# A change to a kernel

A Trainium2 kernel in raw Bass. Each change is traced through the code before it is run; then its result is given, and at the end why.

## The inputs

The reference program's inputs, by name, type and shape:

~~~text
x: float32 [2, 1024, 256]
ctx_1024: float32 [2, 77, 256]
L0_attn_Wq: float32 [256, 1024]
L0_attn_Wk: float32 [256, 1024]
L0_attn_Wv: float32 [256, 1024]
L0_attn_Wo: float32 [1024, 256]
L0_attn_W_feat: float32 [64, 128]
L0_xattn_Wq: float32 [256, 256]
L0_xattn_Wk: float32 [256, 256]
L0_xattn_Wv: float32 [256, 256]
L0_xattn_lambda_q1: float32 [8]
L0_xattn_lambda_q2: float32 [8]
L0_xattn_lambda_k1: float32 [8]
L0_xattn_lambda_k2: float32 [8]
L0_ffn_gate_w: float32 [16, 256]
L0_ffn_e_bias: float32 [16]
L0_ffn_gate_proj: float32 [16, 128, 256]
L0_ffn_up_proj: float32 [16, 128, 256]
L0_ffn_down_proj: float32 [16, 256, 128]
L0_ffn_shared_gate_w: float32 [128, 256]
L0_ffn_shared_up_w: float32 [128, 256]
L0_ffn_shared_down_w: float32 [256, 128]
~~~

## The kernel

This version passes the check below. Parts that the changes do not touch are left out, as marked.

~~~python
from contextlib import ExitStack
import numpy as np
import concourse.bass as bass
from concourse import mybir
ALU = mybir.AluOpType
ACT = mybir.ActivationFunctionType
AX = mybir.AxisListType
F32 = mybir.dt.float32
F16 = mybir.dt.float16
I32 = mybir.dt.int32
P = 128
B, S, D = 2, 1024, 256
CTX = 77
H, HD, NF = 16, 64, 128
PAIRS = H // 2
XHALVES, XD = 32, 8
XV = 16
NE, INTER, NGROUP, PER_GROUP, TOPK_GROUP, TOPK = 16, 128, 4, 4, 2, 4
# ... lines 19 to 22 left out
W_SCALE = 64.0
TB = 512
NT = TB // P
NBLK = B * S // TB
BLK_PER_BATCH = S // TB
KD = D // P
V1 = HD + 1
GH = 4
NG = XHALVES // GH
GN = GH * CTX
GC = 3
CHUNKS = NG * GC
# ... lines 35 to 42 left out
GROUPS = ((0, 1, 2), (3,))
NGRP = len(GROUPS)
GROUP_OF = {b: g for g, blocks in enumerate(GROUPS) for b in blocks}
TOKENS = [len(blocks) * TB for blocks in GROUPS]
REGION = [t + P for t in TOKENS]
TILES = [2 * -(-(t * TOPK // P + NE - 1) // 2) for t in TOKENS]
PAIRS_OF = [t // 2 for t in TILES]
SPARE = [t - n * TOPK // P for t, n in zip(TILES, TOKENS)]
ROWS = [NE * r + s * P for r, s in zip(REGION, SPARE)]
# ... lines 52 to 60 stand in the diff
        if 0 <= g < NBLK * per:
            jobs.append((kind, g // per, g % per))
# ... lines 63 to 81 left out
def chain_jobs(b, s):
    def several(kind, ns):
        return [(kind, b, n) for n in ns]
    jobs = []
    if s == 4:
# ... lines 87 to 112 stand in the diff
    return jobs
def merged(main, extra):
    out, done = [], 0
    for i, job in enumerate(main):
        out.append(job)
        upto = len(extra) * (i + 1) // len(main)
        out += extra[done:upto]
        done = upto
# ... lines 121 to 128 stand in the diff
def schedule():
    jobs = [("values", 0, n) for n in range(2 * NT)]
    jobs += [("project", 0, 0), ("project", 0, 1), ("context", 0, 0)]
    last = H * NBLK + 4
    for t in range(last):
        extra = []
        for b in range(NBLK):
# ... lines 136 to 139 left out
            if t == H * b + 13:
                extra.append(("load stream", b, 0))
            if t == H * b + 1 + H and b % BLK_PER_BATCH == 0:
                extra.append(("load context", b, 0))
            extra += chain_jobs(b, t - H * (b + 1))
        spare = [(g, i) for g in range(NGRP) for i in range(SPARE[g] // SPARE_STEP)]
        if 0 <= t - H - 2 < len(spare):
            extra.append(("spare", *spare[t - H - 2]))
        jobs += merged(attention_jobs(t), extra)
        if t < EXPERTS + 1:
            jobs.append(("setup", 0, t))
        if t == H * NBLK - 8:
            jobs.append(("experts", 0, 0))
        if t == H * NBLK - 1:
# ... lines 154 to 201 stand in the diff
        return (kind, b, n // 2)
# ... lines 203 to 205 left out
           "shared up", "shared down", "prefix", "tile turn", "tile up", "tile turn back", "tile down")
class Signal:
    def __init__(self, sem, per, unit):
        self.sem, self.per, self.unit = sem, per, unit
    def __call__(self, block, n):
        return self.sem, (block * self.per + n) * self.unit
def decoder_layer(nc, x, xT, ctxT, wq, wk, wv, wo, wfeat, xwqT, xwkT, xwvT, lam_q1, lam_q2, lam_k1,
                  lam_k2, gate_wT, e_bias, ffn_w, out):
    with ExitStack() as stack:
        def sb(name, shape, dt=F32):
            return stack.enter_context(nc.sbuf_tensor(name, shape, dt))
        def signal(name, per=1, unit=1):
            return Signal(stack.enter_context(nc.semaphore(name)), per, unit)
# ... lines 219 to 228 left out
        ident = sb("ident", [P, P])
# ... lines 230 to 233 left out
        before_g = sb("before_g", [P, NGROUP, NGROUP], F16)
        count_i = sb("count_i", [P, max(TILES)], I32)
# ... lines 236 to 242 stand in the diff
        lam_sum = sb("lam_sum", [P, 2])
        lam_exp = sb("lam_exp", [P, 2])
        coef = sb("coef", [P, 2 * XV // 2, 1])
# ... lines 246 to 252 stand in the diff
        square = sb("square", [P, 2, TB])
        low_parts = sb("low_parts", [P, 2, 2, TB], F16)
        attn_mem = sb("attn_mem", [P, NT * H * V1 + 4 * TB + 2 * TB + 2 * NT * NF + 3 * NT * P])
        at = [0]
        def carve(mem, pos, cols):
            pos[0] += cols
            return mem[:, pos[0] - cols:pos[0]]
# ... lines 260 to 265 left out
        run = sb("run", [P, 2, NT - 1, V1])
# ... lines 267 to 279 left out
        x_mem = sb("x_mem", [P, 1024])
# ... lines 281 to 309 left out
        e_rank = sb("e_rank", [P, NT, NE])
        chosen = sb("chosen", [P, NT, NE])
# ... lines 312 to 328 stand in the diff
        upto = sb("upto", [P, NE])
        gap_of = sb("gap_of", [P, NE])
        passed_n = ge
        row_f = gd
        expert_i = sb("expert_i", [P, sum(TILES)], I32)
# ... lines 334 to 340 left out
        yT_stage = yT_mem[:, :].bitcast(F32)
# ... lines 342 to 356 left out
        d_high = w_qkv[:, NE * GU:NE * FW].rearrange("p (e c) -> p e c", e=NE)
# ... lines 358 to 371 stand in the diff
        turn = 0
        early = True
        for kind, b, n in SCHEDULE:
# ... lines 375 to 387 left out
        up_scr = nc.dram_tensor("up_split", [2, P, NE, GU], F16, kind="Internal").ap()
        down_scr = nc.dram_tensor("down_split", [2, P, NE, D], F16, kind="Internal").ap()
# ... lines 390 to 397 stand in the diff
        ctx_loaded = signal("ctx_loaded", 1, 16)
# ... lines 399 to 437 left out
        summed = signal("summed", 2)
# ... lines 439 to 445 stand in the diff
        xg_loaded = [signal(f"xg_loaded{r}", 2, 16) for r in range(XG)]
        t_turned = signal("t_turned"); t_high = signal("t_high"); t_low = signal("t_low")
# ... lines 448 to 457 stand in the diff
                  (wq[0:P, :], w_q[:, 0, 0, :], w_q[:, 1, 0, :], yT_stage[:, 2048:3072]),
                  (wq[P:D, :], w_q[:, 0, 1, :], w_q[:, 1, 1, :], yT_stage[:, 3072:4096]),
# ... lines 460 to 463 left out
        for half in range(2):
            rows = wo.rearrange("(c p) n -> p c n", p=P)[:, 4 * half:4 * half + 4, :]
# ... lines 466 to 480 left out
        def loaded(engine, table, most):
            _, values = nc.values_load_multi_w_load_instructions(
                table, engines=[engine], min_val=0, max_val=most,
                skip_runtime_bounds_check_because="counts of tokens bound the row, a minimum bounds the expert")
            return values
# ... lines 486 to 489 left out
        def pair_id(grp, k):
            return PAIR_BASE[grp] + k
        block = stack.enter_context(nc.Block())
        @block.sync
        def _(sp):
# ... lines 495 to 567 left out
            for kind, b, n in SCHEDULE:
                if kind == "project":
                    sp.wait_ge(*p_sql(b, n + 1))
                    pair = qk[:, n % 2, n // 2 % 2, :, :, :]
                    for head in range(2):
                        sp.dma_start(pair[low_rows[head], head, :, :], low_parts[high_rows[head], n % 2, :, :]
                                     ).then_inc(low_moved[n % 4].sem, 16)
                elif kind == "setup":
                    setup(n)
                elif kind == "spare":
# ... lines 578 to 585 stand in the diff
                    sp.wait_ge(*x_low(b - 1, 1))
                    sp.dma_start(x_stage[:, :, :], xT[:, :, bass.ts(b, TB)]).then_inc(xs_loaded.sem, 16)
                elif kind == "load stream":
                    if b >= 2:
                        sp.wait_ge(*scattered[b - 2](0, NT * TOPK))
# ... lines 591 to 606 left out
                elif kind == "experts":
# ... lines 608 to 612 left out
                    else:
                        sp.wait_ge(*p_done(NBLK - 1, H))
                        sp.dma_start(e_high, up_scr[0]).then_inc(e_loaded.sem, 16)
                        sp.dma_start(d_low, down_scr[1]).then_inc(e_loaded.sem, 16)
                        sp.wait_ge(*kf_done(NBLK - 1, H))
                        sp.dma_start(e_low, up_scr[1]).then_inc(e_loaded.sem, 16)
                elif kind == "ends":
                    sp.wait_ge(*end_ready(0, b + 1))
                    for r in loaded(mybir.EngineType.SP, end_i[0:1, b, :], ROWS[b] - P):
                        sp.dma_start(rows_in[b][bass.ds(r, P), :], zero_row[:, :]).then_inc(ends_zeroed[b].sem, 16)
                elif kind == "rows in":
                    i = pair_id(b, n)
                    if n == 0:
                        for bb in GROUPS[b]:
                            sp.wait_ge(*scattered[bb](0, NT * TOPK))
                        sp.wait_ge(*ends_zeroed[b](0, NE))
                        sp.wait_ge(*spare_zeroed(0, sum(SPARE) // SPARE_STEP))
                    if i == 0:
# ... lines 631 to 637 stand in the diff
                        t = TILE_BASE[b] + 2 * n
                        rows_of = loaded(mybir.EngineType.SP, row_i[0:1, t:t + LOADED], ROWS[b] - P)
# ... lines 640 to 656 stand in the diff
            for r in range(2):
                sp.wait_ge(*out_stored[r](0, NBLK // 2))
        @block.gpsimd
        def _(pool):
            pool.memset(ident[:, :], 0.0).then_inc(consts.sem, 1)
            pool.memset(causal[:, :], 1.0).then_inc(consts.sem, 1)
            pool.memset(before_e[:, :, :], 1.0).then_inc(consts.sem, 1)
            pool.memset(before_g[:, :, :], 1.0).then_inc(consts.sem, 1)
            pool.memset(own_half[:, :], 1.0).then_inc(consts.sem, 1)
            pool.memset(tri[:, :], 1.0).then_inc(consts.sem, 1)
            pool.memset(ones[:, :], 1.0).then_inc(consts.sem, 1)
# ... lines 668 to 674 stand in the diff
            pool.affine_select(out=causal[:, :], in_=causal[:, :], compare_op=ALU.is_ge, fill=0.0, base=0,
                               pattern=[[1, P]], channel_multiplier=-1).then_inc(consts.sem, 1)
            pool.affine_select(out=before_e[:, :, :], in_=before_e[:, :, :], compare_op=ALU.is_gt, fill=0.0, base=0,
                               pattern=[[1, NE], [-1, NE]], channel_multiplier=0).then_inc(consts.sem, 1)
            pool.affine_select(out=before_g[:, :, :], in_=before_g[:, :, :], compare_op=ALU.is_gt, fill=0.0, base=0,
                               pattern=[[1, NGROUP], [-1, NGROUP]], channel_multiplier=0).then_inc(consts.sem, 1)
# ... lines 681 to 693 left out
            for kind, b, n in SCHEDULE:
# ... lines 695 to 715 left out
                elif kind == "dispatch":
                    pool.wait_ge(*slots_ready(b, 1))
# ... lines 718 to 739 stand in the diff
                act.wait_ge(*v_done(b, value_turn(b, n)))
                if b:
                    act.wait_ge(*o_done(b - 1, H // 2 * (n % 2 + 1)))
                act.activation(v1[:, n // 2, H // 2 * (n % 2):H // 2 * (n % 2 + 1), 0:HD],
                               bank_of("values", b, n)[:, :].rearrange("p (h d) -> p h d", d=HD), ACT.Copy,
                               scale=1 / W_SCALE).then_inc(v_kept.sem, 1)
# ... lines 746 to 771 left out
            for kind, b, n in SCHEDULE:
# ... lines 773 to 811 left out
                elif kind == "probs":
# ... lines 813 to 821 left out
                    act.activation(prob_full[:, n % FULL, :], bank[:, :], ACT.Exp,
                                   scale=float(XD) ** -0.5).then_inc(pr_exp.sem, 1)
# ... lines 824 to 832 left out
                elif kind == "shared up" and n == 0:
                    act.wait_ge(*su_done(b, 1))
                    act.wait_ge(*pr_low(b, CHUNKS))
                    act.activation(hid_s, bank[:, :], ACT.Tanh, scale=0.5 / W_SCALE).then_inc(s_tanh.sem, 1)
                elif kind == "shared up":
                    act.wait_ge(*s_hid(b, 1))
                    act.activation(hT_s[:, 0, :], hid_s, ACT.Copy).then_inc(s_high.sem, 1)
# ... lines 840 to 854 stand in the diff
                    act.wait_ge(*t_back(0, i + 1))
                    if i >= 2:
                        act.wait_ge(*t_down(0, i - 1))
                    act.activation(hidT[:, i % 2, 0, :], bank[:, 0:2 * P], ACT.Copy).then_inc(t_hhigh.sem, 1)
# ... lines 859 to 868 stand in the diff
            dve.memset(w_feat_low[:, :, :], 0.0).then_inc(zeros_v.sem, 1)
# ... lines 870 to 876 stand in the diff
                if b >= 2:
                    dve.wait_ge(*v_done(b - 2, 2 * NT))
                    dve.wait_ge(*p_done(b - 2, H))
                dve.tensor_copy(x_split[:, b % 2, 0, :, :], x_stage[:, :, :]).then_inc(x_high.sem, 1)
# ... lines 881 to 888 left out
            def setup(s):
                if s == 0:
# ... lines 891 to 893 left out
                    for b in range(B):
                        v_full = banks[VALUE_BANK][0:CTX, D * b:D * b + D].rearrange("p (h d) -> p h d", d=XV)
                        dve.tensor_copy(v_ext[0:CTX, 0, b, :, 0:XV], v_full).then_inc(v_copied.sem, 1)
# ... lines 897 to 903 stand in the diff
# ... lines 904 to 924 left out
                if s == 2 + LATE_PIECES:
# ... lines 926 to 929 left out
                    dve.tensor_scalar(coef[:, 1:XV:2, 0], lam_sum[:, 0:1].to_broadcast([P, XV // 2]), -LAMBDA_INIT,
                                      None, ALU.add).then_inc(coef_ready.sem, 1)
                if s == 3 + LATE_PIECES:
                    dve.wait_ge(*coef_ready(0, 1))
# ... lines 934 to 940 stand in the diff
                    dve.scalar_tensor_tensor(split_to(e)[:, 1, :], fs_in[:, e % 2, :], W_SCALE,
                                             split_to(e)[:, 0, :], ALU.mult, ALU.subtract).then_inc(fs_low.sem, 1)
            steps = [0]
            def mark(ins):
                steps[0] += 1
                ins.then_inc(dve_step.sem, 1)
            def marked():
                dve.wait_ge(*dve_step(0, steps[0]))
            def link(ins):
                mark(ins)
                marked()
# ... lines 952 to 978 left out
            def routing(b, part):
# ... lines 980 to 1005 left out
                else:
                    link(dve.scalar_tensor_tensor(chosen[:, :, :].rearrange(f), e_rank[:, :, :].rearrange(f), TOPK - 0.5,
                                                  score[:, :, :].rearrange(f), ALU.is_lt, ALU.mult))
                    link(dve.tensor_reduce(w_sum[:, :], chosen[:, :, :], AX.X, ALU.add))
# ... lines 1010 to 1017 stand in the diff
                row = filled[:, grp, :]
                wide = [P, NT, TOPK, NE]
# ... lines 1020 to 1023 left out
# ... lines 1024 to 1033 stand in the diff
                row = filled[:, grp, :]
# ... lines 1035 to 1051 left out
                link(dve.tensor_tensor(passed, passed, gap_of[:, :].unsqueeze(1).to_broadcast([P, n, NE]), ALU.mult))
# ... lines 1053 to 1071 stand in the diff
            dve.wait_ge(*w_high(0, FEAT_PIECE + 1))
            dve.wait_ge(*zeros_v(0, 2))
            for head, rows in enumerate(high_rows):
                last = dve.tensor_tensor(w_feat_low[rows, head, :], pieces[FEAT_PIECE][3][rows, :],
                                         w_feat_high[rows, :], ALU.subtract)
            last.then_inc(w_low.sem, 1)
            for kind, b, n in SCHEDULE:
# ... lines 1079 to 1190 left out
                elif kind == "shared down":
# ... lines 1192 to 1194 left out
                    for k in range(2):
                        c = 2 * n + k
                        last = dve.scalar_tensor_tensor(acc[:, c, :], bank[:, D * k:D * k + D], 1 / W_SCALE,
# ... lines 1198 to 1201 left out
                elif kind == "ends":
                    dve.wait_ge(*px_kept(0, GROUPS[b][-1] + 1))
# ... lines 1204 to 1224 stand in the diff
                    dve.wait_ge(*t_hhigh(0, i + 1))
                    dve.tensor_tensor(hidT[:, i % 2, 1, :], bank[:, 0:2 * P], hidT[:, i % 2, 0, :], ALU.subtract
                                      ).then_inc(t_hlow.sem, 1)
                elif kind == "combine":
                    i = NT * b + n
                    total = acc[:, :, :] if b == NBLK - 1 else sums[b % 2]
# ... lines 1231 to 1245 stand in the diff
        @block.tensor
        def _(pe):
            def three_pass(dst, lhs, rhs, first=True, last=True):
                for n, (i, j) in enumerate(((0, 0), (0, 1), (1, 0))):
                    ins = pe.matmul(dst, lhs(i), rhs(j), start=first and n == 0, stop=last and n == 2)
                return ins
# ... lines 1252 to 1255 left out
            for kind, b, n in SCHEDULE:
                if kind in ON_PSUM:
                    index = BANK[job_bank(kind, b, n)]
# ... lines 1259 to 1287 left out
                elif kind == "project":
# ... lines 1289 to 1296 left out
                    last.then_inc(p_done.sem, 1)
# ... lines 1298 to 1304 stand in the diff
                    last.then_inc(turned_k.sem, 1)
# ... lines 1306 to 1467 left out
                elif kind == "tile up":
# ... lines 1469 to 1479 left out
                    for j in range(2):
# ... lines 1481 to 1487 stand in the diff
                    free[index] = [t_act(0, i + 1), t_hid(0, i + 1)]
                elif kind == "tile turn back":
# ... lines 1490 to 1496 stand in the diff
                    i = pair_id(b, n)
# ... lines 1498 to 1505 left out
def kernel(x, ctx_1024, L0_attn_Wq, L0_attn_Wk, L0_attn_Wv, L0_attn_Wo, L0_attn_W_feat, L0_xattn_Wq, L0_xattn_Wk,
# ... lines 1507 to 1516 left out
    gate = by_rows(with_shared(L0_ffn_shared_gate_w, L0_ffn_gate_proj))
    up = by_rows(with_shared(L0_ffn_shared_up_w, L0_ffn_up_proj))
    gate_up = np.concatenate([gate, up], -1).reshape(EXPERTS, P, GU)
    down = np.swapaxes(with_shared(L0_ffn_shared_down_w, L0_ffn_down_proj), 1, 2)
# ... lines 1521 to 1540 left out
~~~

## The check

Each version is built for the chip and then run in the instruction-level simulator with its race detector on. The run must end, and the outputs must be finite and agree with the reference within bounds. A version can fail by a data race, a semaphore race, a deadlock, NaN or inf, wrong values, a read of memory that it has not written, or a refusal by the build. The simulator fills memory that was never written with NaN and refuses most reads of bytes that still belong to an earlier tile.

## Change 1, to the kernel above

~~~diff
--- before.py
+++ after.py
@@ -52,9 +52,11 @@
 TILE_BASE = [sum(TILES[:g]) for g in range(NGRP)]
 PAIR_BASE = [sum(PAIRS_OF[:g]) for g in range(NGRP)]
 SPARE_STEP = 2
-XG = 3
 LOADED = 16
-YG = 4
+RW = D + 2 * NE
+NOWHERE = TOPK * max(TOKENS)
+XG, YB, YG = 8, 3, 3
+UP, BACK, DOWN = 2, 4, 5
 def attention_jobs(t):
     jobs = []
     def add(kind, g, per):
@@ -87,26 +89,26 @@
         jobs += several("project out", range(NT)) + [("norm1", b, 0)]
     if s == 5:
         jobs += several("turn stream", range(2)) + several("queries", range(KD))
-    if s in (7, 8, 9):
-        jobs += several("scores", {7: range(0, 6), 8: range(6, 19), 9: range(19, 32)}[s])
-    if s == 10:
+    if s in (7, 8):
+        jobs += several("scores", {7: range(0, 14), 8: range(14, 32)}[s])
+    if s == 9:
         jobs += several("turn maxima", [0])
-    if 11 <= s <= 15:
-        for n in range(6 * (s - 11), min(6 * (s - 10), CHUNKS) + 0):
+    if 10 <= s <= 14:
+        for n in range(6 * (s - 10), min(6 * (s - 9), CHUNKS)):
             jobs += [("probs", b, n)]
             if n >= 3:
                 jobs += weighs(b, n - 3)
-        if s == 15:
+        if s == 14:
             jobs += weighs(b, CHUNKS - 1) + [("norm2", b, 0)]
+    if s == 15:
+        jobs += several("turn cross", range(2)) + several("gate", [0])
     if s == 16:
-        jobs += several("turn cross", range(2))
+        jobs += several("route", [0]) + several("shared up", range(2)) + several("route", [1])
     if s == 17:
-        jobs += several("gate", [0]) + several("route", [0]) + several("shared up", range(2)) + several("route", [1])
+        jobs += several("route", [2]) + several("shared down", range(2))
     if s == 18:
-        jobs += several("route", [2]) + several("shared down", range(2))
+        jobs += several("route", [3]) + several("prefix", [0])
     if s == 19:
-        jobs += several("route", [3]) + several("prefix", [0])
-    if s == 20:
         jobs += several("dispatch", [0]) + several("keep", [0])
         if b == GROUPS[GROUP_OF[b]][-1]:
             jobs += [("ends", GROUP_OF[b], 0)]
@@ -121,8 +123,8 @@
     return out + extra[done:]
 def tile_jobs(grp, s):
     n, jobs = PAIRS_OF[grp], []
-    for kind, k in (("rows in", s + 2), ("tile turn", s), ("tile up", s - 1), ("tile turn back", s - 2),
-                    ("tile down", s - 3), ("rows out", s - 3)):
+    for kind, k in (("rows in", s + 2), ("tile turn", s), ("tile up", s - UP), ("tile turn back", s - BACK),
+                    ("tile down", s - DOWN)):
         if 0 <= k < n:
             jobs.append((kind, grp, k))
     return jobs
@@ -154,48 +156,47 @@
             jobs.append(("experts", 0, 1))
     b = NBLK - 1
     chain = []
-    for s in range(4, 21):
+    for s in range(4, 20):
         chain.append(chain_jobs(b, s))
-    jobs += chain_jobs(NBLK - 2, last - H * (NBLK - 1))
+    for s in range(last - H * (NBLK - 1), 20):
+        jobs += chain_jobs(NBLK - 2, s)
     jobs += chain[0] + [("table", 0, 0)] + chain[1]
     gaps = {}
-    scores = [j for part in chain[2:6] for j in part]
+    scores = [j for part in chain[2:5] for j in part]
     for i in range(8):
         gaps[1 + i] = scores[4 * i:4 * i + 4]
-    gaps[9] = chain[6]
-    weigh = [j for part in chain[7:12] for j in part]
+    gaps[9] = chain[5]
+    weigh = [j for part in chain[6:11] for j in part]
     per = -(-len(weigh) // 10)
     for i in range(10):
         gaps[10 + i] = weigh[per * i:per * (i + 1)]
-    for i, part in enumerate(chain[12:]):
+    for i, part in enumerate(chain[11:]):
         gaps[21 + i] = part
-    gaps[27] = [("back", 0, 0), ("table", 1, 0), ("back", 1, 0)]
-    for s in range(-2, PAIRS_OF[0] + 4):
+    gaps[26] = [("table", 1, 0)]
+    for s in range(-2, PAIRS_OF[0] + DOWN + 1):
         jobs += merged(tile_jobs(0, s) or [("none", 0, 0)], gaps.pop(s, []))
     for s in sorted(gaps):
         jobs += gaps[s]
     first = [(bb, c) for bb in GROUPS[0] for c in range(NT)]
-    for s in range(-2, PAIRS_OF[1] + 4):
+    for s in range(-2, PAIRS_OF[1] + DOWN + 1):
         extra = []
         if 0 <= s < len(first):
-            bb, c = first[s]
-            if c == 0:
-                extra.append(("load sum", bb, 0))
-            extra.append(("gather", bb, c))
-        if 1 <= s <= len(first):
-            bb, c = first[s - 1]
+            extra.append(("fetch", *first[s]))
+        if 2 <= s < len(first) + 2:
+            bb, c = first[s - 2]
             extra.append(("combine", bb, c))
             if c == NT - 1:
                 extra.append(("norm3", bb, 0))
+        if 4 <= s < len(first) + 4 and first[s - 4][1] == NT - 1:
+            extra.append(("store", first[s - 4][0], 0))
         jobs += merged(tile_jobs(1, s) or [("none", 0, 0)], extra)
     for bb in GROUPS[-1]:
-        if bb != b:
-            jobs.append(("load sum", bb, 0))
-        for c in range(NT):
-            jobs.append(("gather", bb, c))
-        for c in range(NT):
-            jobs.append(("combine", bb, c))
-        jobs.append(("norm3", bb, 0))
+        for c in range(NT + 1):
+            if c < NT:
+                jobs.append(("fetch", bb, c))
+            if c:
+                jobs.append(("combine", bb, c - 1))
+        jobs += [("norm3", bb, 0), ("store", bb, 0)]
     return jobs
 def job_bank(kind, b, n):
     if kind == "weigh":
@@ -236,7 +237,9 @@
         count = sb("count", [P, max(TILES)])
         start_i = sb("start_i", [P, NGRP, NE], I32)
         start = sb("start", [P, NGRP, NE])
-        zero_row = sb("zero_row", [P, D])
+        zero_row = sb("zero_row", [P, RW])
+        token_i = sb("token_i", [P, NT], I32)
+        token_4 = sb("token_4", [P, NT, 1])
         bias = sb("bias", [P, NE])
         lam_in = sb("lam_in", [P, 4, XD])
         lam_prod = sb("lam_prod", [P, 2, XD])
@@ -246,7 +249,8 @@
         x_stage = sb("x_stage", [P, KD, TB])
         x_split_mem = sb("x_split", [P, 2 * 2 * KD * TB], F16)
         x_split = x_split_mem[:, :].rearrange("p (r a k t) -> p r a k t", r=2, a=2, k=KD)
-        stream = sb("stream", [P, 2, NT, D])
+        row_mem = sb("rows", [P, 2, NT, RW])
+        stream = row_mem[:, :, :, 0:D]
         late_mem = sb("late_mem", [P, 3072])
         qk_mem = sb("qk", [P, 2 * 2 * 2 * 2 * TB], F16)
         qk = qk_mem[:, :].rearrange("p (w r h v t) -> p w r h v t", w=2, r=2, h=2, v=2)
@@ -312,17 +316,13 @@
         w_sum = sb("w_sum", [P, NT])
         w_rec = sb("w_rec", [P, NT])
         w_rec2 = sb("w_rec2", [P, NT, 1])
-        weight = sb("weight", [P, NT, NE])
         mask = sb("mask", [P, NT, NE], F16)
         place = sb("place", [P, NT, NE])
         filled = sb("filled", [P, NGRP, NE])
         one_hot = x_mem[:, 0:256].rearrange("p (c k e) -> p c k e", c=NT, k=TOPK)
         picked = x_mem[:, 256:512].rearrange("p (c k e) -> p c k e", c=NT, k=TOPK)
-        slot_f = sb("slot_f", [P, NBLK, NT * TOPK])
-        past = sb("past", [P, NBLK, NT * TOPK])
-        back_i = sb("back_i", [P, NBLK, NT * TOPK], I32)
+        slot_f = sb("slot_f", [P, NT * TOPK])
         slot_i = sb("slot_i", [P, NBLK, NT * TOPK], I32)
-        wk_of = sb("wk_of", [P, NBLK, NT * TOPK])
         used = sb("used", [P, NE])
         used_i = sb("used_i", [P, NE], I32)
         tiles_f = sb("tiles_f", [P, NE])
@@ -358,14 +358,16 @@
         e_low = qk_mem[:, :].rearrange("p (e c) -> p e c", e=NE)
         d_low = x_split_mem[:, :].rearrange("p (e c) -> p e c", e=NE)
         at = [0]
-        xg = carve(attn_mem, at, XG * 2 * D).rearrange("p (r j c) -> p r j c", r=XG, j=2)
-        xgT = carve(attn_mem, at, 2 * 2 * KD * P).bitcast(F16).rearrange("p (r a t) -> p r a t", r=2, a=2)
-        hid = carve(attn_mem, at, 2 * 2 * P).rearrange("p (r j i) -> p r j i", r=2, j=2)
+        xg = carve(attn_mem, at, XG * 2 * RW).rearrange("p (r j c) -> p r j c", r=XG, j=2)
+        xgT = carve(attn_mem, at, 3 * 2 * KD * P).bitcast(F16).rearrange("p (r a t) -> p r a t", r=3, a=2)
+        hid = carve(attn_mem, at, 3 * 2 * P).rearrange("p (r j i) -> p r j i", r=3, j=2)
         hidT = carve(attn_mem, at, 2 * 2 * P).bitcast(F16).rearrange("p (r a t) -> p r a t", r=2, a=2)
-        yb = carve(attn_mem, at, XG * 2 * D).rearrange("p (r j c) -> p r j c", r=XG, j=2)
-        yg = carve(attn_mem, at, YG * TOPK * D).rearrange("p (r k c) -> p r k c", r=YG, k=TOPK)
-        sums = [x_stage[:, :, :].rearrange("p k t -> p (k t)").rearrange("p (t d) -> p t d", t=NT),
-                square[:, :, :].rearrange("p k t -> p (k t)").rearrange("p (t d) -> p t d", t=NT)]
+        yb = carve(attn_mem, at, YB * 2 * D).rearrange("p (r j c) -> p r j c", r=YB, j=2)
+        dest = sb("dest", [P, YB, 2], I32)
+        yg = [m.rearrange("p (k d) -> p k d", k=TOPK)
+              for m in (x_stage[:, :, :].rearrange("p k t -> p (k t)"), square[:, :, :].rearrange("p k t -> p (k t)"),
+                        low_parts[:, :, :, :].rearrange("p a b t -> p (a b t)").bitcast(F32))]
+        sums = [yT_stage[:, 1024 * r:1024 * r + 1024].rearrange("p (t d) -> p t d", t=NT) for r in range(2)]
         banks = [stack.enter_context(nc.psum_tensor(f"ps{i}", [P, 512], F32)) for i in range(8)]
         KEY_BANK, VALUE_BANK = 6, 7
         BANK = {}
@@ -390,8 +392,8 @@
         xk_scr = nc.dram_tensor("xk_blocks", [B, 96, NG, GN], F16, kind="Internal").ap()
         xv_scr = nc.dram_tensor("xv_blocks", [B, P, NG, GC, 2, GV], F16, kind="Internal").ap()
         sum_scr = nc.dram_tensor("sums", [NBLK, P, NT, D], F32, kind="Internal").ap()
-        rows_in = [nc.dram_tensor(f"rows_in{g}", [ROWS[g], D], F32, kind="Internal").ap() for g in range(NGRP)]
-        rows_out = [nc.dram_tensor(f"rows_out{g}", [TILES[g] * P, D], F32, kind="Internal").ap() for g in range(NGRP)]
+        rows_in = [nc.dram_tensor(f"rows_in{g}", [ROWS[g], RW], F32, kind="Internal").ap() for g in range(NGRP)]
+        rows_out = [nc.dram_tensor(f"rows_out{g}", [NOWHERE + 1, D], F32, kind="Internal").ap() for g in range(NGRP)]
         consts = signal("consts")
         own_ready = signal("own_ready"); v_ones = signal("v_ones"); zeros_v = signal("zeros_v")
         c_loaded = signal("c_loaded", 1, 16)
@@ -439,7 +441,7 @@
         mask_ready = signal("mask_ready"); px_done = signal("px_done"); slots_ready = signal("slots_ready")
         px_kept = signal("px_kept")
         scattered = [signal(f"scattered{b}", NT * TOPK, 16) for b in range(NBLK)]
-        sum_stored = signal("sum_stored", 1, 16); table_ready = signal("table_ready"); end_ready = signal("end_ready"); back_ready = signal("back_ready")
+        sum_stored = signal("sum_stored", 1, 16); table_ready = signal("table_ready"); end_ready = signal("end_ready")
         spare_zeroed = signal("spare_zeroed", 1, 16)
         ends_zeroed = [signal(f"ends_zeroed{g}", 1, 16) for g in range(NGRP)]
         e_loaded = signal("e_loaded", 1, 16)
@@ -448,10 +450,10 @@
         t_up = signal("t_up"); t_tanh = signal("t_tanh"); t_act = signal("t_act"); t_hid = signal("t_hid")
         t_back = signal("t_back"); t_hhigh = signal("t_hhigh"); t_hlow = signal("t_hlow")
         t_down = signal("t_down"); t_kept = signal("t_kept")
-        yb_stored = [signal(f"yb_stored{r}", 1, 16) for r in range(XG)]
-        yg_loaded = [signal(f"yg_loaded{r}", TOPK, 16) for r in range(YG)]
+        yb_sent = [signal(f"yb_sent{r}", 2, 16) for r in range(YB)]
+        yg_loaded = [signal(f"yg_loaded{r}", 1, 16) for r in range(YG)]
         sum_loaded = [signal(f"sum_loaded{r}", 1, 16) for r in range(2)]
-        combined = signal("combined", NT)
+        folded = signal("folded")
         out_stored = [signal(f"out_stored{r}", 1, 16) for r in range(2)]
         pieces = [(wv[0:P, :], w_v[:, 0, 0, :], w_v[:, 1, 0, :], yT_stage[:, 0:1024]),
                   (wv[P:D, :], w_v[:, 0, 1, :], w_v[:, 1, 1, :], yT_stage[:, 1024:2048]),
@@ -578,8 +580,8 @@
                     first = NE * REGION[b] + P * SPARE_STEP * n
                     rows = rows_in[b][first:first + P * SPARE_STEP, :].rearrange("(r p) d -> p r d", p=P)
                     if (b, n) == (0, 0):
-                        sp.wait_ge(*v_ones(0, 5))
-                    sp.dma_start(rows, zero_row[:, :].unsqueeze(1).to_broadcast([P, SPARE_STEP, D])
+                        sp.wait_ge(*v_ones(0, 6))
+                    sp.dma_start(rows, zero_row[:, :].unsqueeze(1).to_broadcast([P, SPARE_STEP, RW])
                                  ).then_inc(spare_zeroed.sem, 16)
                 elif kind == "load x":
                     sp.wait_ge(*x_high(b - 1, 1))
@@ -631,7 +633,7 @@
                         sp.wait_ge(*o_done(NBLK - 1, H))
                         sp.wait_ge(*run_ready(NBLK - 1, H))
                     if i >= XG:
-                        sp.wait_ge(*t_turned(0, i - XG + 1))
+                        sp.wait_ge(*t_kept(0, i - XG + 1))
                     if n == 0:
                         sp.wait_ge(*table_ready(0, b + 1))
                     if 2 * n % LOADED == 0:
@@ -640,17 +642,24 @@
                     for j in range(2):
                         sp.dma_start(xg[:, i % XG, j, :], rows_in[b][bass.ds(rows_of[(2 * n + j) % LOADED], P), :]
                                      ).then_inc(xg_loaded[i % XG].sem, 16)
-                elif kind == "rows out":
-                    i = pair_id(b, n)
-                    sp.wait_ge(*t_kept(0, i + 1))
-                    tiles = rows_out[b][2 * P * n:2 * P * (n + 1), :].rearrange("(j p) d -> p j d", p=P)
-                    sp.dma_start(tiles, yb[:, i % XG, :, :]).then_inc(yb_stored[i % XG].sem, 16)
-                elif kind == "load sum":
-                    if b >= 2:
-                        sp.wait_ge(*out_stored[b % 2](0, b // 2))
-                    sp.wait_ge(*sum_stored(b, 1))
-                    sp.dma_start(sums[b % 2], sum_scr[b]).then_inc(sum_loaded[b % 2].sem, 16)
-                elif kind == "norm3":
+                elif kind == "fetch":
+                    i = NT * b + n
+                    blocks = GROUPS[GROUP_OF[b]]
+                    if (b, n) == (blocks[0], 0):
+                        pairs = PAIR_BASE[GROUP_OF[b]] + len(range(PAIRS_OF[GROUP_OF[b]]))
+                        for r in range(YB):
+                            sp.wait_ge(*yb_sent[r](len(range(r, pairs, YB)), 0))
+                    if i >= YG:
+                        sp.wait_ge(*folded(0, i - YG + 1))
+                    first = TOPK * (TB * blocks.index(b) + P * n)
+                    sp.dma_start(yg[i % YG], rows_out[GROUP_OF[b]][first:first + TOPK * P, :].rearrange(
+                        "(p k) d -> p k d", k=TOPK)).then_inc(yg_loaded[i % YG].sem, 16)
+                    if n == 0 and b < NBLK - 1:
+                        if b >= 2:
+                            sp.wait_ge(*out_stored[b % 2](0, b // 2))
+                        sp.wait_ge(*sum_stored(b, 1))
+                        sp.dma_start(sums[b % 2], sum_scr[b]).then_inc(sum_loaded[b % 2].sem, 16)
+                elif kind == "store":
                     sp.wait_ge(*normed[2](b, NT))
                     done = acc[:, :, :] if b == NBLK - 1 else sums[b % 2]
                     sp.dma_start(out[:, b, :, :], done).then_inc(out_stored[b % 2].sem, 16)
@@ -668,7 +677,8 @@
             pool.iota(count_i[:, :], [[1, max(TILES)]], base=0, channel_multiplier=0).then_inc(consts.sem, 1)
             for g in range(NGRP):
                 pool.iota(start_i[:, g, :], [[REGION[g], NE]], base=0, channel_multiplier=0).then_inc(consts.sem, 1)
-            made = 8 + NGRP
+            pool.iota(token_i[:, :], [[TOPK * P, NT]], base=0, channel_multiplier=TOPK).then_inc(consts.sem, 1)
+            made = 9 + NGRP
             pool.wait_ge(consts.sem, made)
             pool.affine_select(out=ident[:, :], in_=ident[:, :], compare_op=ALU.not_equal, fill=1.0, base=0,
                                pattern=[[-1, P]], channel_multiplier=1).then_inc(consts.sem, 1)
@@ -718,22 +728,14 @@
                     for j in range(NT * TOPK):
                         pool.indirect_dma_start(
                             rows_in[GROUP_OF[b]], bass.IndirectOffsetOnAxis(ap=slot_i[:, b, j:j + 1], axis=0),
-                            stream[:, b % 2, j // TOPK, :], None).then_inc(scattered[b].sem, 16)
-                elif kind == "gather":
-                    i = NT * b + n
-                    if n == 0 and b == GROUPS[GROUP_OF[b]][0]:
-                        upto_pair = PAIR_BASE[GROUP_OF[b]] + PAIRS_OF[GROUP_OF[b]]
-                        pool.wait_ge(*back_ready(0, GROUP_OF[b] + 1))
-                        for r in range(XG):
-                            pool.wait_ge(*yb_stored[r](len(range(r, upto_pair, XG)), 0))
-                    if i >= YG:
-                        pool.wait_ge(*combined(0, i - YG + 1))
-                    for k in range(TOPK):
-                        j = TOPK * n + k
+                            row_mem[:, b % 2, j // TOPK, :], None).then_inc(scattered[b].sem, 16)
+                elif kind == "tile down":
+                    i = pair_id(b, n)
+                    pool.wait_ge(*t_kept(0, i + 1))
+                    for j in range(2):
                         pool.indirect_dma_start(
-                            yg[:, i % YG, k, :], None, rows_out[GROUP_OF[b]],
-                            bass.IndirectOffsetOnAxis(ap=back_i[:, b, j:j + 1], axis=0)
-                        ).then_inc(yg_loaded[i % YG].sem, 16)
+                            rows_out[b], bass.IndirectOffsetOnAxis(ap=dest[:, i % YB, j:j + 1], axis=0),
+                            yb[:, i % YB, j, :], None).then_inc(yb_sent[i % YB].sem, 16)
         @block.scalar
         def _(act):
             def keep_values(b, n):
@@ -840,15 +842,15 @@
                 elif kind == "tile turn":
                     i = pair_id(b, n)
                     act.wait_ge(*t_turned(0, i + 1))
-                    if i >= 2:
-                        act.wait_ge(*t_up(0, i - 1))
-                    act.activation(xgT[:, i % 2, 0, :], bank[:, :], ACT.Copy).then_inc(t_high.sem, 1)
+                    if i >= 3:
+                        act.wait_ge(*t_up(0, i - 2))
+                    act.activation(xgT[:, i % 3, 0, :], bank[:, :], ACT.Copy).then_inc(t_high.sem, 1)
                 elif kind == "tile up":
                     i = pair_id(b, n)
                     act.wait_ge(*t_up(0, i + 1))
-                    if i >= 2:
-                        act.wait_ge(*t_back(0, i - 1))
-                    act.activation(hid[:, i % 2, :, :], bank[:, :].rearrange("p (j c) -> p j c", j=2)[:, :, 0:P],
+                    if i >= 3:
+                        act.wait_ge(*t_back(0, i - 2))
+                    act.activation(hid[:, i % 3, :, :], bank[:, :].rearrange("p (j c) -> p j c", j=2)[:, :, 0:P],
                                    ACT.Tanh, scale=0.5 / W_SCALE).then_inc(t_tanh.sem, 1)
                 elif kind == "tile turn back":
                     i = pair_id(b, n)
@@ -859,10 +861,19 @@
                 elif kind == "tile down":
                     i = pair_id(b, n)
                     act.wait_ge(*t_down(0, i + 1))
-                    if i >= XG:
-                        act.wait_ge(*yb_stored[i % XG](i // XG, 0))
-                    act.activation(yb[:, i % XG, :, :].rearrange("p j c -> p (j c)"), bank[:, :],
-                                   ACT.Copy).then_inc(t_kept.sem, 1)
+                    if 2 * n % LOADED == 0:
+                        t = TILE_BASE[b] + 2 * n
+                        if n == 0:
+                            act.wait_ge(*table_ready(0, b + 1))
+                        experts = loaded(mybir.EngineType.Activation, expert_i[0:1, t:t + LOADED], NE - 1)
+                    if i >= YB:
+                        act.wait_ge(*yb_sent[i % YB](i // YB, 0))
+                    for j in range(2):
+                        e = experts[(2 * n + j) % LOADED]
+                        act.activation(dest[:, i % YB, j:j + 1], xg[:, i % XG, j, bass.ds(e + (D + NE), 1)], ACT.Copy)
+                        last = act.activation(yb[:, i % YB, j, :], bank[:, D * j:D * j + D], ACT.Copy,
+                                              scale=xg[:, i % XG, j, bass.ds(e + D, 1)])
+                    last.then_inc(t_kept.sem, 1)
         @block.vector
         def _(dve):
             dve.memset(xv[:, :, :, :, :], 0.0).then_inc(zeros_v.sem, 1)
@@ -870,7 +881,8 @@
             dve.memset(neg_half[:, :], -0.5).then_inc(v_ones.sem, 1)
             dve.memset(v1[:, :, :, HD:V1], 1.0).then_inc(v_ones.sem, 1)
             dve.memset(coef[:, :, :], 1.0).then_inc(v_ones.sem, 1)
-            dve.memset(zero_row[:, :], 0.0).then_inc(v_ones.sem, 1)
+            dve.memset(zero_row[:, 0:D + NE], 0.0).then_inc(v_ones.sem, 1)
+            dve.memset(zero_row[:, D + NE:RW], float(NOWHERE)).then_inc(v_ones.sem, 1)
             dve.memset(gap_of[:, :], 0.0).then_inc(v_ones.sem, 1)
             def split_x(b):
                 dve.wait_ge(*xs_loaded(b, 1))
@@ -897,7 +909,7 @@
                         dve.wait_ge(*v_copied(0, 2 * b + 3))
                         dve.tensor_tensor(v_ext[0:CTX, 1, b, :, 0:XV], v_full, v_ext[0:CTX, 0, b, :, 0:XV],
                                           ALU.subtract).then_inc(v_copied.sem, 1)
-                    dve.wait_ge(consts.sem, 15 + NGRP)
+                    dve.wait_ge(consts.sem, 16 + NGRP)
                     dve.tensor_reduce(own_row[:, :, 0], own_half[:, :].rearrange("p (q j) -> p j q", j=GH), AX.X,
                                       ALU.add).then_inc(own_ready.sem, 1)
                     dve.wait_ge(*own_ready(0, 1))
@@ -934,7 +946,8 @@
                     dve.tensor_copy(count[:, :], count_i[:, :]).then_inc(coef_ready.sem, 1)
                     dve.tensor_copy(start[:, :, :], start_i[:, :, :]).then_inc(coef_ready.sem, 1)
                     dve.tensor_copy(filled[:, :, :], start_i[:, :, :]).then_inc(coef_ready.sem, 1)
-                    dve.wait_ge(*coef_ready(0, 4))
+                    dve.tensor_copy(token_4[:, :, 0], token_i[:, :]).then_inc(coef_ready.sem, 1)
+                    dve.wait_ge(*coef_ready(0, 5))
                 if 1 <= s <= EXPERTS:
                     e = s - 1
                     dve.wait_ge(*fs_high(0, e + 1))
@@ -1010,8 +1023,11 @@
                     link(dve.tensor_scalar(w_sum[:, :], w_sum[:, :], 1e-20, None, ALU.add))
                     link(dve.reciprocal(w_rec[:, :], w_sum[:, :]))
                     link(dve.tensor_scalar(w_rec2[:, :, 0], w_rec[:, :], SCALING / W_SCALE, None, ALU.mult))
-                    link(dve.tensor_tensor(weight[:, :, :], chosen[:, :, :],
+                    mark(dve.tensor_tensor(row_mem[:, b % 2, :, D:D + NE], chosen[:, :, :],
                                            w_rec2[:, :, :].to_broadcast([P, NT, NE]), ALU.mult))
+                    at_group = TOPK * TB * GROUPS[GROUP_OF[b]].index(b)
+                    mark(dve.scalar_tensor_tensor(row_mem[:, b % 2, :, D + NE:RW], e_rank[:, :, :], float(at_group),
+                                                  token_4[:, :, :].to_broadcast([P, NT, NE]), ALU.add, ALU.add))
             def slots(b):
                 grp = GROUP_OF[b]
                 bank = bank_of("prefix", b, 0)
@@ -1024,10 +1040,8 @@
                 link(dve.tensor_tensor(one_hot, e_rank[:, :, :].unsqueeze(2).to_broadcast(wide),
                                        count[:, 0:TOPK].unsqueeze(1).unsqueeze(3).to_broadcast(wide), ALU.is_equal))
                 link(dve.tensor_tensor(picked, one_hot, place[:, :, :].unsqueeze(2).to_broadcast(wide), ALU.mult))
-                link(dve.tensor_reduce(slot_f[:, b, :], picked.rearrange("p c k e -> p (c k) e"), AX.X, ALU.add))
-                dve.tensor_copy(slot_i[:, b, :], slot_f[:, b, :]).then_inc(slots_ready.sem, 1)
-                link(dve.tensor_tensor(picked, one_hot, weight[:, :, :].unsqueeze(2).to_broadcast(wide), ALU.mult))
-                link(dve.tensor_reduce(wk_of[:, b, :], picked.rearrange("p c k e -> p (c k) e"), AX.X, ALU.add))
+                link(dve.tensor_reduce(slot_f[:, :], picked.rearrange("p c k e -> p (c k) e"), AX.X, ALU.add))
+                dve.tensor_copy(slot_i[:, b, :], slot_f[:, :]).then_inc(slots_ready.sem, 1)
             def table(grp):
                 n = TILES[grp]
                 span = slice(TILE_BASE[grp], TILE_BASE[grp] + n)
@@ -1053,19 +1067,6 @@
                 link(dve.tensor_reduce(row_f[:, 0:n], passed, AX.X, ALU.add))
                 link(dve.scalar_tensor_tensor(row_f[:, 0:n], count[:, 0:n], float(P), row_f[:, 0:n], ALU.mult, ALU.add))
                 dve.tensor_copy(row_i[:, span], row_f[:, 0:n]).then_inc(table_ready.sem, 1)
-            def back(grp):
-                blocks = slice(GROUPS[grp][0], GROUPS[grp][-1] + 1)
-                n = len(GROUPS[grp]) * NT * TOPK
-                flat = "p b j -> p (b j)"
-                slot, gone = slot_f[:, blocks, :].rearrange(flat), past[:, blocks, :].rearrange(flat)
-                behind = x_mem[:, 0:n * NE].rearrange("p (i e) -> p i e", e=NE)
-                link(dve.tensor_scalar(gone, slot, -float(REGION[grp]), None, ALU.add))
-                link(dve.tensor_tensor(behind, start[:, grp, :].unsqueeze(1).to_broadcast([P, n, NE]),
-                                       gone.unsqueeze(2).to_broadcast([P, n, NE]), ALU.is_le))
-                link(dve.tensor_tensor(behind, behind, gap_of[:, :].unsqueeze(1).to_broadcast([P, n, NE]), ALU.mult))
-                link(dve.tensor_reduce(gone, behind, AX.X, ALU.add))
-                link(dve.tensor_tensor(gone, slot, gone, ALU.subtract))
-                dve.tensor_copy(back_i[:, blocks, :].rearrange(flat), gone).then_inc(back_ready.sem, 1)
             split_x(0)
             for n in range(QKV_PIECES):
                 split_low(n)
@@ -1204,21 +1205,19 @@
                     dve.tensor_copy(end_i[:, b, :], filled[:, b, :]).then_inc(end_ready.sem, 1)
                 elif kind == "table":
                     table(b)
-                elif kind == "back":
-                    back(b)
                 elif kind == "tile turn":
                     i = pair_id(b, n)
                     dve.wait_ge(*t_high(0, i + 1))
-                    dve.tensor_tensor(xgT[:, i % 2, 1, :], bank[:, :], xgT[:, i % 2, 0, :], ALU.subtract
+                    dve.tensor_tensor(xgT[:, i % 3, 1, :], bank[:, :], xgT[:, i % 3, 0, :], ALU.subtract
                                       ).then_inc(t_low.sem, 1)
                 elif kind == "tile up":
                     i = pair_id(b, n)
                     up = bank[:, :].rearrange("p (j c) -> p j c", j=2)
                     dve.wait_ge(*t_tanh(0, i + 1))
-                    dve.scalar_tensor_tensor(hid[:, i % 2, :, :], hid[:, i % 2, :, :], 1.0, up[:, :, 0:P], ALU.add,
+                    dve.scalar_tensor_tensor(hid[:, i % 3, :, :], hid[:, i % 3, :, :], 1.0, up[:, :, 0:P], ALU.add,
                                              ALU.mult).then_inc(t_act.sem, 1)
                     dve.wait_ge(*t_act(0, i + 1))
-                    dve.scalar_tensor_tensor(hid[:, i % 2, :, :], hid[:, i % 2, :, :], 0.5 / W_SCALE ** 2, up[:, :, P:2 * P],
+                    dve.scalar_tensor_tensor(hid[:, i % 3, :, :], hid[:, i % 3, :, :], 0.5 / W_SCALE ** 2, up[:, :, P:2 * P],
                                              ALU.mult, ALU.mult).then_inc(t_hid.sem, 1)
                 elif kind == "tile turn back":
                     i = pair_id(b, n)
@@ -1231,15 +1230,11 @@
                     if b < NBLK - 1 and n == 0:
                         dve.wait_ge(*sum_loaded[b % 2](0, b // 2 + 1))
                     dve.wait_ge(*yg_loaded[i % YG](i // YG + 1, 0))
-                    for k in range(TOPK):
-                        j = TOPK * n + k
-                        ins = dve.scalar_tensor_tensor(total[:, n, :], yg[:, i % YG, k, :], wk_of[:, b, j:j + 1],
-                                                       total[:, n, :], ALU.mult, ALU.add)
-                        if k < TOPK - 1:
-                            link(ins)
-                        else:
-                            ins.then_inc(combined.sem, 1)
-                            dve.wait_ge(*combined(b, n + 1))
+                    four = yg[i % YG]
+                    link(dve.tensor_tensor(four[:, 0:2, :], four[:, 0:2, :], four[:, 2:4, :], ALU.add))
+                    link(dve.tensor_tensor(four[:, 0, :], four[:, 0, :], four[:, 1, :], ALU.add))
+                    dve.tensor_tensor(total[:, n, :], four[:, 0, :], total[:, n, :], ALU.add).then_inc(folded.sem, 1)
+                    dve.wait_ge(*folded(0, i + 1))
                     statistics(n, total)
                 elif kind == "norm3":
                     normalize(2, b, acc[:, :, :] if b == NBLK - 1 else sums[b % 2])
@@ -1298,7 +1293,7 @@
                     free[index] = [p_sq(b, n + 1), p_low(b, n + 1)]
                 elif kind == "turn keys":
                     if (b, n) == (0, 0):
-                        pe.wait_ge(consts.sem, 15 + NGRP)
+                        pe.wait_ge(consts.sem, 16 + NGRP)
                     pe.wait_ge(*kf_exp(b, n + 1))
                     for c in range(NT):
                         last = pe.transpose(bank[:, P * c:P * c + P], kf[:, n % 2, P * c:P * c + P], ident[:, :])
@@ -1481,7 +1476,7 @@
                         e = expert_of[b, n, j]
                         for k in range(KD):
                             m = KD * j + k
-                            last = three_pass(bank[:, D * j:D * j + D], lambda a: xgT[:, i % 2, a, P * m:P * m + P],
+                            last = three_pass(bank[:, D * j:D * j + D], lambda a: xgT[:, i % 3, a, P * m:P * m + P],
                                               lambda a: (e_high, e_low)[a][:, bass.ds(e, 1), D * k:D * k + D],
                                               k == 0, k == KD - 1)
                     last.then_inc(t_up.sem, 1)
@@ -1490,7 +1485,7 @@
                     i = pair_id(b, n)
                     pe.wait_ge(*t_hid(0, i + 1))
                     for j in range(2):
-                        last = pe.transpose(bank[:, P * j:P * j + P], hid[:, i % 2, j, :], ident[:, :])
+                        last = pe.transpose(bank[:, P * j:P * j + P], hid[:, i % 3, j, :], ident[:, :])
                     last.then_inc(t_back.sem, 1)
                     free[index] = [t_hhigh(0, i + 1), t_hlow(0, i + 1)]
                 elif kind == "tile down":
~~~

### Trace

1. The hunks in order.
- Constants: `XG, YB, YG = 8, 3, 3`, RW=256+32=288, NOWHERE=4*1536=6144, UP/BACK/DOWN=2/4/5.
- Chain: scores in two steps, everything after them one step earlier (the gate two), last step 19.
- `tile_jobs`: new lags, "rows out" gone.
- `schedule`: tail loop, gap indices, "fetch"/"combine"/"store" jobs, "back" gone.
- Buffers: `zero_row` widened, `token_i`, `token_4`, `row_mem`, `dest`. `weight`, `past`, `back_i`, `wk_of` go. `slot_f` is one block wide.
- `attn_mem` carved anew. `yg` on x_stage, square, low_parts; `sums` on yT_stage.
- DRAM: `rows_in` 288 wide, `rows_out` 6145 rows.
- Semaphores: `yb_sent`, `folded` in; `back_ready`, `yb_stored`, `combined` out.
- SP: `v_ones(0, 6)`, `t_kept` guard, fetch, store. Pool: iota, row scatter, scatter in tile down. ACT: xgT/hid by three, dest and scaled yb. DVE: memsets, token copy, routing, slots, combine. PE: slot indices and consts count.

2. Schedule. last = 16*4+4 = 68. Block 2 gets s = 67-48 = 19 in the main loop, so `range(20, 20)` is rightly empty. Chain holds s=4..19, 16 parts: [2:5] scores, [5] maxima, [6:11] weights, [11:] five parts at gaps 21..25, table 1 at 26. Probs run n=0..23 for s=10..13; s=14 is empty of probs and finishes the weighs, the same shape as before. Nothing is dropped.

3. Space. `attn_mem` has 4160+2048+1024+1024+1536 = 9792 columns. Carve: xg 8*2*288=4608, xgT 1536 (6144), hid 768 (6912), hidT 512 (7424), yb 1536 (8960). It fits. Outside it, growth of about 1.2 KiB is offset by the removed tables.

4. Does xg slot 7 (columns 4032 to 4608) reach attention data still in use? Pair 0 waits `o_done(NBLK - 1, H)` and `run_ready(NBLK - 1, H)`, and SP issues pair 7 later. The names living at 4160 and up are on lines left out. The printed waits cover the end of PE attention and DVE's running sums; no printed reader follows them.

5. Counts. v_ones: neg_half 1, v1 2, coef 3, zero_row 4 and 5, gap_of 6; SP waits 6. Consts: seven memsets, count_i, NGRP, token_i make 9+NGRP, and both printed final waits move from 15 to 16. coef_ready becomes 5 and the wait is 5.

6. Destination index. token_i = 512c+4p, the at_group value is 2048 times the block's place, and rank 0..3 is added. Fetch reads `first = TOPK * (TB * place + P * n)` with "(p k)". Block 1, n=2, p=5, rank 3: 2048+1024+20+3 = 3095; fetch first = 4*(512+256) = 3072, plus 23 = 3095. It agrees. Values to 6144 are exact in fp32. Each token has chosen ranks 0..3, so rows 0..6143 and 0..2047 are all written. Pad rows carry 6144, a legal row of 6145, and weight 0.

7. Are the scatter sources ready? `row_mem[..., D:]` is written with mark; the later links in slots wait on dve_step before the copy that increments slots_ready, which Pool waits for. The old scatter from the same half: `load stream` waits `scattered[b - 2](0, NT * TOPK)`, and DVE must consume that load before routing block b. Closed, given the stream-load wait on an omitted line. slot_f is rewritten one block later, after many linked DVE steps.

8. xg ring. At s, rows in takes pair s+2 and waits t_kept ≥ s-5, which is pair s-6, whose tile down stands in step s-1. No cycle. t_kept follows ACT's reads of the weight columns, and t_down implies PE's read.

9. xgT: ACT at pair i waits t_up ≥ i-2 (pair i-3 up, step s-1). hid: up of pair s-2 needs back of s-5, step s-1. hidT keeps two slots: back of s-4 needs down of s-6, step s-1. All three rings close.

10. yb and dest. ACT pair 3 waits yb_sent[0](1,0)=32, two DMAs of 16. Pair 47: slot 2, 15*32=480. Pool waits `t_kept(0, i + 1)`, placed on the last of four ACT instructions; the Trainium skill's ScalarE queue is strict FIFO, and the kernel's w_low increment also sits only on its last DVE write. SP's final wait is 16*32=512. Could group 1's sends fill group 0's wait early? Pair 32 uses slot 2, and ACT first waits 10*32=320, exactly SP's threshold. No mixing.

11. New ACT operands. Registers come from `expert_i`, after table_ready(b+1); max 15+272+1 = 288, in bounds. The scale is a [P,1] fp32 SBUF operand; the Trainium skill's ScalarE page ("ScalarE: Activation LUTs") allows a per-partition scale pointer. A register-held start of it is not refused by any printed rule. dest is SBUF int32 from exact integers.

12. Fetch. i≥3 waits folded ≥ i-2; combine i-3 stands at s=i-1. Block 2's sum load waits out_stored[0] ≥ 16; store 0 is at s=7, fetch (2,0) at s=8, norm3 0 at s=5. In the last block, fetch c precedes combine c-1. No cycle.

13. Aliases. The first fetch waits for all 32 pairs, thus past every chain job of block 3 (gap 25) on PE, ACT and DVE. x_stage, square, low_parts and yT_stage had their attention uses earlier. acc is separate, since it outlives a block while yT is rewritten. The old readers of these bytes are done.

14. Combine: two linked in-place adds, then the add into total with folded, waited on before statistics. The weight with SCALING/W_SCALE now rides on the ACT scale. Same arithmetic, another order.

15. Does row 6144 race? The two DMAs of a pair, and those of up to three pairs, may all write it unordered, and a DMA of padding repeats the index. The Trainium skill's DMA page says a repeated index keeps one writer's data. No fetch reads 6144, and pad values are 0. As memory traffic it is unordered; whether the detector follows data-dependent indices is not shown. The scatters into rows_in are also unordered but truly disjoint, so they do not settle it.

16. Weighing: counts, rings, indices and aliases close. The riskiest new access is the unordered writes to the dump row. For real rows, the line that closes it is `sp.wait_ge(*yb_sent[r](len(range(r, pairs, YB)), 0))` before any fetch. Second is the register-offset scale operand. A pass is forecast, with a race report on row 6144 as the main alternative.

Verdict before the run: it passes the check (chance of passing: 66 in 100).

### Result

The version failed with a data race.

~~~text
RaceCondition: Single-core race (core 0)
WRITE(rows_out0) without proper synchronization with prior op WRITE(rows_out0) that updates yb_sent1 to 64, but this WRITE only waited on yb_sent1 >= 32. Both are SDMA packets (numbered per (queue, engine) ring, over the whole run, in the order their producers registered them): prior is packets on SWDGE queue 0 (qPoolDynamic) engines 12,13,14,15 (#57 on engine 0); current is packets on SWDGE queue 0 (qPoolDynamic) engines 8,9,10,11,12,13,14,15 (#58 on engine 0): the two DMAs spray these bytes over their engines differently (or the simulator does not know which engine moves which byte of one of [cut]
Prior Instruction I-2159 :  PL DMACopy out=[dt.float32@rows_out0_set:[[256, 6145], [1, 256]]] in=[dt.float32@attn_mem_set+8192:[[9792, 128], [1, 256]], dt.int32@dest_set+3:[[6, 128], [1, 1]], R[Pool_last_index_2157]] queue=qPoolDynamic mode=Copy oob_is_err=True cce_op=AluOpType.bypass single_packet=False ant_dge_precooked=False  update:S[yb_sent1]+=16
Current Instruction I-2171 :  PL DMACopy out=[dt.float32@rows_out0_set:[[256, 6145], [1, 256]]] in=[dt.float32@attn_mem_set+8448:[[9792, 128], [1, 256]], dt.int32@dest_set+4:[[6, 128], [1, 1]], R[Pool_last_index_2169]] queue=qPoolDynamic mode=Copy oob_is_err=True cce_op=AluOpType.bypass single_packet=False ant_dge_precooked=False  update:S[yb_sent2]+=16
~~~

## Trying a fix

Step 15 found it: 6144 repeats across tiles. `yb_sent1` reaching 64 is pair 4's second send; the write that waited only for 32 is pair 5's first, into `rows_out0`; the message's ring explanation is cut. Each send needs its predecessor's full count, also within a pair.

~~~diff
--- before.py
+++ after.py
@@ -734,4 +734,8 @@
                     pool.wait_ge(*t_kept(0, i + 1))
                     for j in range(2):
+                        if j:
+                            pool.wait_ge(*yb_sent[i % YB](i // YB, 1))
+                        elif i:
+                            pool.wait_ge(*yb_sent[(i - 1) % YB]((i - 1) // YB + 1, 0))
                         pool.indirect_dma_start(
                             rows_out[b], bass.IndirectOffsetOnAxis(ap=dest[:, i % YB, j:j + 1], axis=0),
~~~

Pair 5 now waits for 64 on `yb_sent1`, and its second send for 48 on `yb_sent2`. Each later increment of a waited semaphore is issued after the wait, so counts cannot mix, and each send awaited was already issued, so no cycle forms. Repeated indices inside one DMA remain; their data is never fetched. The main risk is the tail behind this fault: fetches into reused buffers, or wrong values. Chance of passing: 77 in 100.

The patched version passed the check.

The run confirms that full counts between sends cure the race; nothing was run on a chip. "Each send needs its predecessor's full count" is too strong: sends that share no row need no order. The patch therefore adds more order than the fault needs, and gives up all overlap between tile-down scatters, real rows included. A DMA with several padding rows still repeats index 6144 within itself; one writer's data is kept there, and no fetch reads that row.

## Why change 1 failed

Two DMAs that write the same bytes need a completion wait between them: a write after an earlier write is not ordered within one ring, and nothing is ordered across engines. Before the change, SP stored each pair to its own fixed range, `rows_out[b][2 * P * n:2 * P * (n + 1), :]`, so no two sends met. After it, every padding row is sent to row 6144, and no completion wait orders the sends of up to three pairs. The message names `rows_out0` and not the row; the row is read from `float(NOWHERE)` in `zero_row` and from the `ends` writes of that row. That the real rows differ rests on the ranking, which is on lines left out.

A chip would not be harmed: fetch reads only rows below 6144 and the writers hold zeros. Only the checker objects.

The trace in hindsight. Step 15 reached the exact fault, "may all write it unordered", then set it aside with "whether the detector follows data-dependent indices is not shown". Step 16 forecast a pass on that footing.

The printed code did bear on it. The passing kernel issues `NT * TOPK` = 16 indirect scatters per block into one `rows_in` tensor with no wait between them, and it passed. SP's `ends` writes go into the same tensor from another queue after `end_ready`, with no printed wait for the scatters of the group's last block. A detector that took the whole tensor as written would be expected to object. One that follows the indices and one that passes over scatters would both stay quiet, so step 15 is right that those scatters do not settle it. The false step is step 16: its "indices" do not close for row 6144, and it forecast a pass with an unordered shared write found and left open.

The page on repeated indices concerns one DMA and supplies no order between two. That no fetch reads row 6144 shows harmlessness, not order. Step 10's `yb_sent` counts are right, but they guard slot reuse and the fetch, not two sends to one row; the patched version waits on the same semaphores between sends. The carve's end at 8960 and slot 2's count of 320 before group 1 also stand.

To carry over. When a gather becomes a scatter and padding is sent to a dump row, check that the dump rows differ between DMAs in flight, or that a completion wait separates those DMAs; a row nobody reads is still a write-write race to the checker. Unordered disjoint scatters that pass show only that the checker does not take each scatter as a write of the whole tensor.
